# Feed-forward, retention and feed-forward layers over blocks of 256 tokens

A Trainium2 kernel in raw Bass, and a series of changes to it. Each change is traced through the code, then its result is given.

The kernel takes the tokens in blocks of 256 and pipelines three layers across rounds: round `i` runs the first feed-forward layer of block `i`, the retention of block `i - 1` and the second feed-forward layer of block `i - 2`. Each engine has its own instruction stream; `rounds` unrolls four rounds at the start and four at the end and loops over the others in pairs. In the products with weights the tensor engine multiplies fp32 operands that are split into a high and a low part, the scalar and vector engines evacuate the eight PSUM banks, and gpsimd computes inverse deviations, low parts and the spread state `state_bd`. The banks serve several uses within a round, so bank 0, for example, holds the query product, one set of scores, a state update and a transpose in turn. All order between engines comes from explicit semaphores, whose counts grow with the block number.

## The inputs

The reference program's inputs, by name, type and shape:

~~~text
L0_attn_hidden_states: float32 [1, 4096, 256]
L0_attn_rel_pos: float32 [1]
L0_attn_Wq: float32 [256, 256]
L0_attn_Wk: float32 [256, 256]
L0_attn_Wv: float32 [256, 256]
L0_attn_Wo: float32 [256, 256]
L0_ffn_W_r: float32 [256, 256]
L0_ffn_W_k: float32 [256, 256]
L0_ffn_W_v: float32 [256, 256]
L0_ffn_mu_r: float32 [256]
L0_ffn_mu_k: float32 [256]
~~~

## The kernel

This version passes the check below.

~~~python
from contextlib import ExitStack
import numpy as np
import concourse.bass as bass
from concourse import mybir
F32 = mybir.dt.float32
F32R = mybir.dt.float32r
ALU = mybir.AluOpType
ACT = mybir.ActivationFunctionType
P = 128
D = 256
G = D // P
TILES = 2
BT = TILES * P
HEADS = 8
HD = D // HEADS
HG = P // HD
EPS = 1e-5
FFN1, RET, FFN2 = 0, 1, 2
def build(nc, x_in, weights, mu_in, ident_in, decay_in, decq_in, deck_in, gstate_in, mask_in, x_out):
    tokens = x_in.shape[0]
    NB = tokens // BT
    x_blocks = x_in.rearrange("(n t p) c -> n p t c", t=TILES, p=P)
    out_blocks = x_out.rearrange("(n t p) c -> n p t c", t=TILES, p=P)
    with ExitStack() as ctx:
        def sb(name, shape, dt=F32):
            return ctx.enter_context(nc.sbuf_tensor(name, [P] + shape, dt))
        def sem(name):
            return ctx.enter_context(nc.semaphore(name))
        def sem3(name):
            return [sem(f"{name}_{s}") for s in ("ffn1", "ret", "ffn2")]
        W_R, W_K, W_V, W_Q, W_KEY, W_VAL, W_O = range(7)
        w_f32 = [sb(f"w_f32_{w}", [G, D]) for w in range(7)]
        w_hi = [sb(f"w_hi_{w}", [G, D], F32R) for w in range(7)]
        w_lo = [sb(f"w_lo_{w}", [G, D], F32R) for w in range(7)]
        mu = sb("mu", [2, G])
        ident = sb("ident", [P])
        decay = sb("decay", [HG, G, P])
        decq = sb("decq", [G, BT])
        deck = sb("deck", [BT // P, D])
        gstate = sb("gstate", [G, HD])
        mask = sb("mask", [G, HG, HD])
        exponent = sb("exponent", [TILES])
        eps = sb("eps", [TILES])
        x0 = [sb(f"x0_{k}", [TILES, D]) for k in range(2)]
        x1 = [sb(f"x1_{k}", [TILES, D]) for k in range(2)]
        x2 = [sb(f"x2_{k}", [TILES, D]) for k in range(2)]
        y = sb("y", [TILES, D])
        stats = [sb(f"stats_{s}", [TILES, 6]) for s in range(3)]
        moments = [sb(f"moments_{s}", [TILES, 2]) for s in range(3)]
        var_eps = [sb(f"var_eps_{s}", [TILES]) for s in range(3)]
        rstd = [sb(f"rstd_{s}", [TILES]) for s in range(3)]
        xn = [sb(f"xn_{s}", [TILES, D]) for s in range(3)]
        def ffn(name, shape, dt=F32):
            return {f: sb(f"{name}_{f}", shape, dt) for f in (FFN1, FFN2)}
        xnT = ffn("xnT", [G, BT + 1])
        dT = ffn("dT", [G, BT])
        xkT, xrT = ffn("xkT", [G, BT]), ffn("xrT", [G, BT])
        xk_hi, xk_lo = ffn("xk_hi", [G, BT], F32R), ffn("xk_lo", [G, BT], F32R)
        xr_hi, xr_lo = ffn("xr_hi", [G, BT], F32R), ffn("xr_lo", [G, BT], F32R)
        reluT, sqT = ffn("reluT", [G, BT]), ffn("sqT", [G, BT])
        ka_hi, ka_lo = ffn("ka_hi", [G, BT], F32R), ffn("ka_lo", [G, BT], F32R)
        rgate, gatedx = ffn("rgate", [TILES, D]), ffn("gatedx", [TILES, D])
        xa_hi, xa_lo = sb("xa_hi", [G, BT], F32R), sb("xa_lo", [G, BT], F32R)
        qT, kT = sb("qT", [G, BT]), sb("kT", [G, BT])
        vrow, krow = sb("vrow", [TILES, D]), sb("krow", [TILES, D])
        attn = sb("attn", [HG, G, TILES, P])
        state = sb("state", [G, HD])
        state_bd = sb("state_bd", [G, HG, HD])
        state_dec = sb("state_dec", [G, HD])
        o_hi, o_lo = sb("o_hi", [G, BT], F32R), sb("o_lo", [G, BT], F32R)
        bank = [ctx.enter_context(nc.psum_tensor(f"bank{b}", [P, 512], F32)) for b in range(8)]
        def halves(b):
            return bank[b][:].rearrange("p (g t) -> p g t", g=2)
        B_Q, B_KEY, B_VAL, B_KROW = 0, 1, 2, 3
        B_HID1, B_GATE1, B_T2 = 4, 5, 6
        B_SCORES = 0
        B_OUT1, B_HID2, B_GATE2 = 7, 4, 5
        B_OT, B_T1, B_TRET, B_OUT2, B_Y = 6, 1, 0, 3, 2
        B_U = (0, 7)
        B_LAST_OUT = (3, 2)
        B_T = {FFN1: B_T1, RET: B_TRET, FFN2: B_T2}
        B_HID, B_GATE, B_OUT = {FFN1: B_HID1, FFN2: B_HID2}, {FFN1: B_GATE1, FFN2: B_GATE2}, {FFN1: B_OUT1, FFN2: B_OUT2}
        w_loaded = [sem(f"w_loaded{w}") for w in range(7)]
        ident_loaded, mu_loaded = sem("ident_loaded"), sem("mu_loaded")
        tables_loaded = sem("tables_loaded")
        w_hi_ready = [sem(f"w_hi_ready{w}") for w in range(7)]
        w_lo_ready = [sem(f"w_lo_ready{w}") for w in range(7)]
        halo_zeroed, state_zeroed = sem("halo_zeroed"), sem("state_zeroed")
        exponent_set, eps_set = sem("exponent_set"), sem("eps_set")
        x0_loaded, y_stored = sem("x0_loaded"), sem("y_stored")
        stats_ready = sem3("stats_ready")
        moments_ready = sem3("moments_ready")
        var_ready = sem3("var_ready")
        rstd_ready = sem3("rstd_ready")
        xn_ready = sem3("xn_ready")
        xnT_psum = sem3("xnT_psum")
        halo_ready, xnT_ready = sem3("halo_ready"), sem3("xnT_ready")
        d_ready = sem3("d_ready")
        mixed = sem3("mixed")
        xk_hi_ready, xr_hi_ready = sem3("xk_hi_ready"), sem3("xr_hi_ready")
        xk_lo_ready = sem3("xk_lo_ready")
        xr_lo_ready = sem3("xr_lo_ready")
        hid_psum, gate_psum, out_psum = sem3("hid_psum"), sem3("gate_psum"), sem3("out_psum")
        relu_ready, gate_ready = sem3("relu_ready"), sem3("gate_ready")
        sq_ready = sem3("sq_ready")
        ka_hi_ready, ka_lo_ready = sem3("ka_hi_ready"), sem3("ka_lo_ready")
        gated = sem3("gated")
        xout_ready = sem3("xout_ready")
        xnT_half, d_half = sem3("xnT_half"), sem3("d_half")
        xk_hi_half, xk_lo_half = sem3("xk_hi_half"), sem3("xk_lo_half")
        last_out_psum, last_gated, last_y = sem("last_out_psum"), sem("last_gated"), sem("last_y")
        xa_hi_ready, xa_lo_ready = sem("xa_hi_ready"), sem("xa_lo_ready")
        q_psum, key_psum, val_psum, krow_psum = sem("q_psum"), sem("key_psum"), sem("val_psum"), sem("krow_psum")
        q_ready, key_ready, val_ready = sem("q_ready"), sem("key_ready"), sem("val_ready")
        krow_ready = sem("krow_ready")
        scores_psum = sem("scores_psum")
        attn_ready = sem("attn_ready")
        inter_done = sem("inter_done")
        u_psum = sem("u_psum")
        state_scaled = sem("state_scaled")
        state_ready = sem("state_ready")
        state_bd_ready = sem("state_bd_ready")
        y_psum = sem("y_psum")
        o_hi_ready, o_lo_ready = sem("o_hi_ready"), sem("o_lo_ready")
        def rounds(engine, one_round):
            for i in range(4):
                one_round(i, i % 2)
            with engine.Fori(2, NB // 2 - 1) as pair:
                one_round(2 * pair, 0)
                one_round(2 * pair + 1, 1)
            for i in range(NB - 2, NB + 2):
                one_round(i, i % 2)
        def active(i, lag):
            return not isinstance(i, int) or 0 <= i - lag < NB
        def first(i):
            return isinstance(i, int) and i == 0
        def second(i):
            return isinstance(i, int) and i == 1
        def last_retention(i):
            return isinstance(i, int) and i == NB
        def draining(i):
            return isinstance(i, int) and i == NB + 1
        def split(engine, w):
            engine.wait_ge(w_loaded[w], 16)
            engine.tensor_copy(w_hi[w][:], w_f32[w][:]).then_inc(w_hi_ready[w], 1)
            engine.wait_ge(w_hi_ready[w], 1)
            engine.tensor_tensor(w_lo[w][:], w_f32[w][:], w_hi[w][:].bitcast(F32), ALU.subtract).then_inc(w_lo_ready[w], 1)
        block = ctx.enter_context(nc.Block())
        @block.sync
        def _(sp):
            sp.dma_start(x0[0][:], x_blocks[0]).then_inc(x0_loaded, 16)
            for w in (W_K, W_R, W_V, W_Q, W_KEY, W_VAL, W_O):
                sp.dma_start(w_f32[w][:], weights[w].rearrange("(g p) d -> p g d", g=G)).then_inc(w_loaded[w], 16)
            sp.wait_ge(x0_loaded, 16)
            sp.dma_start(x0[1][:], x_blocks[1]).then_inc(x0_loaded, 16)
            for table, source in ((decq, decq_in), (deck, deck_in), (gstate, gstate_in), (mask, mask_in), (decay, decay_in)):
                sp.dma_start(table[:], source).then_inc(tables_loaded, 16)
            def one_round(i, k):
                if active(i, 0) and active(i, -2):
                    sp.wait_ge(xout_ready[FFN1], i + 1)
                    sp.wait_ge(x0_loaded, 16 * i + 32)
                    sp.dma_start(x0[k][:], x_blocks[i + 2]).then_inc(x0_loaded, 16)
                if active(i, 2):
                    n = i - 2
                    if draining(i):
                        for t in range(TILES):
                            sp.wait_ge(last_y, t + 1)
                            sp.dma_start(out_blocks[n][:, t, :], y[:, t, :]).then_inc(y_stored, 16)
                    else:
                        sp.wait_ge(xout_ready[FFN2], n + 1)
                        sp.dma_start(out_blocks[n], y[:]).then_inc(y_stored, 16)
            rounds(sp, one_round)
            sp.wait_ge(y_stored, 16 * (NB - 1) + 16 * TILES)
        @block.gpsimd
        def _(pool):
            pool.memset(exponent[:], -0.5).then_inc(exponent_set, 1)
            pool.memset(eps[:], EPS).then_inc(eps_set, 1)
            for s in (FFN1, FFN2):
                pool.memset(xnT[s][:, :, BT:BT + 1], 0.0).then_inc(halo_zeroed, 1)
            pool.memset(state[:], 0.0).then_inc(state_zeroed, 1)
            pool.memset(state_bd[:], 0.0).then_inc(state_zeroed, 1)
            pool.wait_ge(exponent_set, 1)
            pool.wait_ge(eps_set, 1)
            def inverse_std(s, n):
                pool.wait_ge(moments_ready[s], 2 * n + 2)
                pool.wait_ge(rstd_ready[s], n)
                pool.tensor_tensor(var_eps[s][:], moments[s][:, :, 1], eps[:], ALU.add).then_inc(var_ready[s], 1)
                pool.wait_ge(var_ready[s], n + 1)
                pool.wait_ge(xn_ready[s], 2 * n)
                pool.tensor_tensor(rstd[s][:], var_eps[s][:], exponent[:], ALU.pow).then_inc(rstd_ready[s], 1)
            def xk_low(f, n):
                pool.wait_ge(xk_hi_ready[f], n + 1)
                pool.wait_ge(hid_psum[f], n)
                pool.tensor_tensor(xk_lo[f][:], xkT[f][:], xk_hi[f][:].bitcast(F32), ALU.subtract).then_inc(xk_lo_ready[f], 1)
            def xr_low(f, n):
                pool.wait_ge(xr_hi_ready[f], n + 1)
                pool.wait_ge(gate_psum[f], n)
                pool.tensor_tensor(xr_lo[f][:], xrT[f][:], xr_hi[f][:].bitcast(F32), ALU.subtract).then_inc(xr_lo_ready[f], 1)
            def square_low(f, n):
                pool.wait_ge(sq_ready[f], n + 1)
                pool.wait_ge(ka_hi_ready[f], n + 1)
                pool.wait_ge(out_psum[f], n)
                pool.tensor_tensor(ka_lo[f][:], sqT[f][:], ka_hi[f][:].bitcast(F32), ALU.subtract).then_inc(ka_lo_ready[f], 1)
            def spread_state(c, n):
                pool.wait_ge(state_ready, 2 * n + c + 1)
                pool.wait_ge(inter_done, 2 * n + c + 1)
                pool.tensor_tensor(state_bd[:], state[:].unsqueeze(2).broadcast_to([P, G, HG, HD]),
                                   mask[:], ALU.mult).then_inc(state_bd_ready, 1)
            inverse_std(FFN1, 0)
            split(pool, W_R)
            split(pool, W_V)
            inverse_std(FFN1, 1)
            xr_low(FFN1, 0)
            split(pool, W_KEY)
            pool.wait_ge(tables_loaded, 16 * 5)
            def one_round(i, k):
                a, f2 = i - 1, i - 2
                if active(i, -1) and not first(i):
                    inverse_std(FFN1, i + 1)
                if first(i):
                    xr_low(FFN1, 1)
                elif active(i, 0) and not second(i):
                    square_low(FFN1, i)
                if active(i, 2) and not draining(i):
                    xr_low(FFN2, f2)
                if active(i, 0):
                    inverse_std(RET, i)
                if active(i, 1):
                    spread_state(0, a)
                if active(i, 2) and not draining(i) and not last_retention(i):
                    square_low(FFN2, f2)
                if active(i, 1):
                    spread_state(1, a)
                if last_retention(i):
                    square_low(FFN2, f2)
                if last_retention(i):
                    inverse_std(FFN2, a)
                if active(i, 2) and not draining(i):
                    pool.wait_ge(gated[FFN2], f2 + 1)
                    pool.wait_ge(y_stored, 16 * f2)
                    pool.tensor_tensor(y[:], x2[k][:], gatedx[FFN2][:], ALU.add).then_inc(xout_ready[FFN2], 1)
                if active(i, -1) and not first(i):
                    xk_low(FFN1, i + 1)
                if active(i, 1) and not last_retention(i):
                    inverse_std(FFN2, a)
                if active(i, -1) and not first(i):
                    xr_low(FFN1, i + 1)
            rounds(pool, one_round)
        @block.scalar
        def _(act):
            act.dma_start(ident[:], ident_in).then_inc(ident_loaded, 16)
            act.dma_start(mu[:], mu_in).then_inc(mu_loaded, 16)
            act.preload_act_table(ACT.Sigmoid)
            def evacuate_T(f, n):
                act.wait_ge(xnT_psum[f], n + 1)
                act.wait_ge(mixed[f], 4 * n)
                act.wait_ge(xnT_ready[f], n)
                act.activation(xnT[f][:, :, 0:1], xnT[f][:, :, BT:BT + 1], ACT.Copy).then_inc(halo_ready[f], 1)
                act.wait_ge(halo_ready[f], n + 1)
                act.activation(xnT[f][:, :, 1:BT + 1], halves(B_T[f]), ACT.Copy).then_inc(xnT_ready[f], 1)
            def evacuate_T_by_halves(f, n):
                act.wait_ge(xnT_psum[f], n + 1)
                act.wait_ge(mixed[f], 4 * n)
                act.wait_ge(xnT_ready[f], n)
                act.activation(xnT[f][:, :, 0:1], xnT[f][:, :, BT:BT + 1], ACT.Copy).then_inc(halo_ready[f], 1)
                act.wait_ge(halo_ready[f], n + 1)
                act.activation(xnT[f][:, 0, 1:BT + 1], halves(B_T[f])[:, 0, :], ACT.Copy).then_inc(xnT_half[f], 1)
                act.activation(xnT[f][:, 1, 1:BT + 1], halves(B_T[f])[:, 1, :], ACT.Copy).then_inc(xnT_ready[f], 1)
            def mix_high_by_halves(f, n):
                act.wait_ge(hid_psum[f], n)
                for g, done in zip(range(G), (xk_hi_half[f], xk_hi_ready[f])):
                    act.wait_ge(mixed[f], 4 * n + g + 1)
                    act.activation(xk_hi[f][:, g, :], xkT[f][:, g, :], ACT.Copy).then_inc(done, 1)
                act.wait_ge(mixed[f], 4 * n + 4)
                act.wait_ge(gate_psum[f], n)
                act.activation(xr_hi[f][:], xrT[f][:], ACT.Copy).then_inc(xr_hi_ready[f], 1)
            def mix_high(f, n):
                act.wait_ge(mixed[f], 4 * n + 2)
                act.wait_ge(hid_psum[f], n)
                act.activation(xk_hi[f][:], xkT[f][:], ACT.Copy).then_inc(xk_hi_ready[f], 1)
                act.wait_ge(mixed[f], 4 * n + 4)
                act.wait_ge(gate_psum[f], n)
                act.activation(xr_hi[f][:], xrT[f][:], ACT.Copy).then_inc(xr_hi_ready[f], 1)
            def relu(f, n):
                act.wait_ge(hid_psum[f], n + 1)
                act.wait_ge(ka_hi_ready[f], n)
                act.activation(reluT[f][:], halves(B_HID[f]), ACT.Relu).then_inc(relu_ready[f], 1)
            def square(f, n):
                act.wait_ge(relu_ready[f], n + 1)
                act.wait_ge(ka_lo_ready[f], n)
                act.activation(sqT[f][:], reluT[f][:], ACT.Square).then_inc(sq_ready[f], 1)
                act.wait_ge(out_psum[f], n)
                act.activation(ka_hi[f][:], reluT[f][:], ACT.Square).then_inc(ka_hi_ready[f], 1)
            def sigmoid(f, n):
                act.wait_ge(gate_psum[f], n + 1)
                act.wait_ge(gated[f], n)
                act.activation(rgate[f][:], halves(B_GATE[f]), ACT.Sigmoid).then_inc(gate_ready[f], 1)
            act.wait_ge(halo_zeroed, 2)
            evacuate_T_by_halves(FFN1, 0)
            mix_high_by_halves(FFN1, 0)
            def one_round(i, k):
                a, f2 = i - 1, i - 2
                if active(i, 1):
                    act.wait_ge(key_psum, a + 1)
                    act.wait_ge(scores_psum, 4 * a)
                    act.activation(kT[:], halves(B_KEY), ACT.Copy).then_inc(key_ready, 1)
                    act.wait_ge(val_psum, a + 1)
                    act.wait_ge(u_psum, 2 * a)
                    act.activation(vrow[:], halves(B_VAL), ACT.Copy).then_inc(val_ready, 1)
                if active(i, 0) and not second(i):
                    relu(FFN1, i)
                if active(i, 2) and not draining(i):
                    evacuate_T(FFN2, f2)
                if first(i):
                    square(FFN1, 0)
                    evacuate_T(FFN1, 1)
                    sigmoid(FFN1, 0)
                elif active(i, 0) and not second(i):
                    square(FFN1, i)
                    sigmoid(FFN1, i)
                if draining(i):
                    evacuate_T_by_halves(FFN2, f2)
                    mix_high_by_halves(FFN2, f2)
                elif active(i, 2):
                    mix_high(FFN2, f2)
                if active(i, 2):
                    if not last_retention(i):
                        relu(FFN2, f2)
                        square(FFN2, f2)
                        sigmoid(FFN2, f2)
                if first(i):
                    mix_high(FFN1, 1)
                    relu(FFN1, 1)
                    square(FFN1, 1)
                    sigmoid(FFN1, 1)
                elif active(i, -1):
                    evacuate_T(FFN1, i + 1)
                if active(i, 1):
                    act.wait_ge(inter_done, 2 * a + 2)
                    act.wait_ge(y_psum, a)
                    act.activation(o_hi[:], halves(B_OT), ACT.Copy).then_inc(o_hi_ready, 1)
                if last_retention(i):
                    relu(FFN2, f2)
                    square(FFN2, f2)
                    sigmoid(FFN2, f2)
                if active(i, 0):
                    act.wait_ge(xnT_psum[RET], i + 1)
                    act.wait_ge(val_psum, i)
                    act.activation(xa_hi[:], halves(B_TRET), ACT.Copy).then_inc(xa_hi_ready, 1)
                if active(i, -1) and not first(i):
                    mix_high(FFN1, i + 1)
            rounds(act, one_round)
        @block.vector
        def _(dve):
            def layer_stats(s, n, x):
                stats_count = 2 * n + 2 if isinstance(n, int) else dve.to_reg(2 * n + 2)
                dve.wait_ge(moments_ready[s], 2 * n)
                dve.wait_ge(xn_ready[s], 2 * n)
                for t in range(TILES):
                    dve.bn_stats(stats[s][:, t, :], x[:, t, :]).then_inc(stats_ready[s], 1)
                dve.wait_ge(x0_loaded, 16)
                dve.wait_ge(stats_ready[s], stats_count)
                dve.wait_ge(xn_ready[s], 2 * n)
                for t in range(TILES):
                    dve.bn_aggr(moments[s][:, t, :], stats[s][:, t, :]).then_inc(moments_ready[s], 1)
            def normalize(s, n, x):
                dve.wait_ge(rstd_ready[s], n + 1)
                dve.wait_ge(xnT_psum[s], n)
                for t in range(TILES):
                    dve.tensor_scalar(xn[s][:, t, :], x[:, t, :], moments[s][:, t, 0:1], rstd[s][:, t:t + 1],
                                      ALU.subtract, ALU.mult).then_inc(xn_ready[s], 1)
            def mix(f, n):
                dve.wait_ge(xnT_ready[f], n + 1)
                dve.wait_ge(mixed[f], 4 * n)
                dve.tensor_tensor(dT[f][:], xnT[f][:, :, 1:BT + 1], xnT[f][:, :, 0:BT], ALU.subtract).then_inc(d_ready[f], 1)
                dve.wait_ge(d_ready[f], n + 1)
                dve.wait_ge(xk_lo_ready[f], n)
                dve.wait_ge(xr_lo_ready[f], n)
                for which, out in ((1, xkT[f]), (0, xrT[f])):
                    for g in range(G):
                        dve.scalar_tensor_tensor(out=out[:, g, :], in0=dT[f][:, g, :], scalar=mu[:, which, g:g + 1],
                                                 in1=xnT[f][:, g, 0:BT], op0=ALU.mult, op1=ALU.add).then_inc(mixed[f], 1)
            def xk_low(f, n):
                dve.wait_ge(xk_hi_ready[f], n + 1)
                dve.wait_ge(hid_psum[f], n)
                dve.tensor_tensor(xk_lo[f][:], xkT[f][:], xk_hi[f][:].bitcast(F32), ALU.subtract).then_inc(xk_lo_ready[f], 1)
            def xr_low(f, n):
                dve.wait_ge(xr_hi_ready[f], n + 1)
                dve.wait_ge(gate_psum[f], n)
                dve.tensor_tensor(xr_lo[f][:], xrT[f][:], xr_hi[f][:].bitcast(F32), ALU.subtract).then_inc(xr_lo_ready[f], 1)
            def mix_by_halves(f, n):
                def mixed_half(which, out, g):
                    dve.scalar_tensor_tensor(out=out[:, g, :], in0=dT[f][:, g, :], scalar=mu[:, which, g:g + 1],
                                             in1=xnT[f][:, g, 0:BT], op0=ALU.mult, op1=ALU.add).then_inc(mixed[f], 1)
                dve.wait_ge(mixed[f], 4 * n)
                dve.wait_ge(xk_lo_ready[f], n)
                dve.wait_ge(xr_lo_ready[f], n)
                for g, (into, done) in enumerate(((xnT_half[f], d_half[f]), (xnT_ready[f], d_ready[f]))):
                    count = 1 if g == 0 else n + 1
                    dve.wait_ge(into, count)
                    dve.tensor_tensor(dT[f][:, g, :], xnT[f][:, g, 1:BT + 1], xnT[f][:, g, 0:BT], ALU.subtract).then_inc(done, 1)
                    dve.wait_ge(done, count)
                    mixed_half(1, xkT[f], g)
                dve.wait_ge(hid_psum[f], n)
                for g, (into, done) in enumerate(((xk_hi_half[f], xk_lo_half[f]), (xk_hi_ready[f], xk_lo_ready[f]))):
                    dve.wait_ge(into, 1 if g == 0 else n + 1)
                    dve.tensor_tensor(xk_lo[f][:, g, :], xkT[f][:, g, :], xk_hi[f][:, g, :].bitcast(F32), ALU.subtract).then_inc(done, 1)
                for g in range(G):
                    mixed_half(0, xrT[f], g)
            def square_low(f, n):
                dve.wait_ge(sq_ready[f], n + 1)
                dve.wait_ge(ka_hi_ready[f], n + 1)
                dve.wait_ge(out_psum[f], n)
                dve.tensor_tensor(ka_lo[f][:], sqT[f][:], ka_hi[f][:].bitcast(F32), ALU.subtract).then_inc(ka_lo_ready[f], 1)
            def add_ffn1(n, k):
                dve.wait_ge(gated[FFN1], n + 1)
                if not isinstance(n, int) or n >= 2:
                    dve.wait_ge(xout_ready[RET], n - 1)
                dve.tensor_tensor(x1[k][:], x0[k][:], gatedx[FFN1][:], ALU.add).then_inc(xout_ready[FFN1], 1)
            def gate(f, n):
                dve.wait_ge(out_psum[f], n + 1)
                dve.wait_ge(gate_ready[f], n + 1)
                dve.wait_ge(xout_ready[f], n)
                dve.scalar_tensor_tensor(out=gatedx[f][:], in0=halves(B_OUT[f]), scalar=0.5, in1=rgate[f][:],
                                         op0=ALU.mult, op1=ALU.mult).then_inc(gated[f], 1)
            def mask_scores(n, begin, end):
                for r in range(begin, end):
                    dve.wait_ge(scores_psum, 4 * n + r + 1)
                    dve.wait_ge(inter_done, 2 * n)
                    dve.tensor_tensor(attn[:, r, :, :, :], bank[B_SCORES + r][:].rearrange("p (g c i) -> p g c i", g=G, c=TILES),
                                      decay[:, r, :, :].unsqueeze(2).broadcast_to([P, G, TILES, P]), ALU.mult).then_inc(attn_ready, 1)
            def scale_state(c, n):
                dve.wait_ge(state_ready, 2 * n + c)
                dve.tensor_tensor(state_dec[:], state[:], gstate[:], ALU.mult).then_inc(state_scaled, 1)
            def update_state(c, n):
                dve.wait_ge(state_bd_ready, 2 * n + c)
                dve.wait_ge(state_scaled, 2 * n + c + 1)
                dve.wait_ge(u_psum, 2 * n + c + 1)
                dve.tensor_tensor(state[:], bank[B_U[c]][:, 0:G * HD].rearrange("p (g e) -> p g e", g=G), state_dec[:],
                                  ALU.add).then_inc(state_ready, 1)
            dve.wait_ge(x0_loaded, 16)
            layer_stats(FFN1, 0, x0[0])
            normalize(FFN1, 0, x0[0])
            split(dve, W_K)
            dve.wait_ge(mu_loaded, 16)
            mix_by_halves(FFN1, 0)
            dve.wait_ge(x0_loaded, 32)
            layer_stats(FFN1, 1, x0[1])
            split(dve, W_Q)
            normalize(FFN1, 1, x0[1])
            square_low(FFN1, 0)
            mix(FFN1, 1)
            def one_round(i, k):
                a, f2 = i - 1, i - 2
                if second(i):
                    dve.wait_ge(tables_loaded, 16 * 5)
                if active(i, 1):
                    dve.wait_ge(q_psum, a + 1)
                    dve.wait_ge(inter_done, 2 * a)
                    dve.tensor_tensor(qT[:], halves(B_Q), decq[:], ALU.mult).then_inc(q_ready, 1)
                    dve.wait_ge(krow_psum, a + 1)
                    dve.wait_ge(u_psum, 2 * a)
                    dve.tensor_tensor(krow[:], halves(B_KROW), deck[:], ALU.mult).then_inc(krow_ready, 1)
                if active(i, -1) and not first(i):
                    dve.wait_ge(x0_loaded, 16 * i + 32)
                    layer_stats(FFN1, i + 1, x0[1 - k])
                if draining(i):
                    mix_by_halves(FFN2, f2)
                    xr_low(FFN2, f2)
                elif active(i, 2):
                    mix(FFN2, f2)
                    xk_low(FFN2, f2)
                if active(i, -1) and not first(i):
                    normalize(FFN1, i + 1, x0[1 - k])
                if second(i):
                    dve.wait_ge(xout_ready[FFN1], 2)
                    layer_stats(RET, 1, x1[1])
                if active(i, 1):
                    mask_scores(a, 0, 2)
                if active(i, 0) and not second(i):
                    gate(FFN1, i)
                if active(i, 1):
                    mask_scores(a, 2, 3)
                if first(i):
                    xk_low(FFN1, 1)
                if active(i, 0) and not second(i):
                    add_ffn1(i, k)
                if active(i, 1):
                    scale_state(0, a)
                if active(i, 0) and not second(i):
                    dve.wait_ge(xout_ready[FFN1], i + 1)
                    layer_stats(RET, i, x1[k])
                if active(i, 1):
                    mask_scores(a, 3, 4)
                if active(i, 1):
                    update_state(0, a)
                if active(i, 0):
                    normalize(RET, i, x1[k])
                if first(i):
                    square_low(FFN1, 1)
                if active(i, 1):
                    scale_state(1, a)
                    update_state(1, a)
                    dve.wait_ge(o_hi_ready, a + 1)
                    dve.wait_ge(y_psum, a)
                    dve.tensor_tensor(o_lo[:], halves(B_OT), o_hi[:].bitcast(F32), ALU.subtract).then_inc(o_lo_ready, 1)
                if active(i, 0):
                    dve.wait_ge(xa_hi_ready, i + 1)
                    dve.wait_ge(val_psum, i)
                    dve.tensor_tensor(xa_lo[:], halves(B_TRET), xa_hi[:].bitcast(F32), ALU.subtract).then_inc(xa_lo_ready, 1)
                if first(i):
                    gate(FFN1, 1)
                    add_ffn1(1, 1)
                    split(dve, W_VAL)
                    split(dve, W_O)
                if draining(i):
                    square_low(FFN2, f2)
                if draining(i):
                    dve.wait_ge(gate_ready[FFN2], f2 + 1)
                    dve.wait_ge(xout_ready[FFN2], f2)
                    dve.wait_ge(y_stored, 16 * f2)
                    for t in range(TILES):
                        dve.wait_ge(last_out_psum, t + 1)
                        dve.scalar_tensor_tensor(out=gatedx[FFN2][:, t, :], in0=halves(B_LAST_OUT[t])[:, t, :], scalar=0.5,
                                                 in1=rgate[FFN2][:, t, :], op0=ALU.mult, op1=ALU.mult).then_inc(last_gated, 1)
                        dve.wait_ge(last_gated, t + 1)
                        dve.tensor_tensor(y[:, t, :], x2[k][:, t, :], gatedx[FFN2][:, t, :], ALU.add).then_inc(last_y, 1)
                elif active(i, 2) and not last_retention(i):
                    gate(FFN2, f2)
                if active(i, -1) and not first(i):
                    mix(FFN1, i + 1)
                if active(i, 1):
                    dve.wait_ge(y_psum, a + 1)
                    if not isinstance(i, int) or a >= 2:
                        dve.wait_ge(xout_ready[FFN2], a - 1)
                    dve.tensor_tensor(x2[1 - k][:], halves(B_Y), x1[1 - k][:], ALU.add).then_inc(xout_ready[RET], 1)
                    dve.wait_ge(xout_ready[RET], a + 1)
                    layer_stats(FFN2, a, x2[1 - k])
                    normalize(FFN2, a, x2[1 - k])
                    if last_retention(i):
                        gate(FFN2, f2)
            rounds(dve, one_round)
        @block.tensor
        def _(pe):
            def transpose_T(s, n):
                pe.wait_ge(xn_ready[s], 2 * n + 2)
                out = halves(B_T[s])
                for g in range(G):
                    for t in range(TILES):
                        mm = pe.transpose(out[:, g, t * P:(t + 1) * P], xn[s][:, t, g * P:(g + 1) * P], ident[:])
                mm.then_inc(xnT_psum[s], 1)
            def product_T(b, w, hi, lo):
                for m in range(G):
                    cols = slice(m * P, (m + 1) * P)
                    passes = [(w_hi[w], hi), (w_lo[w], hi), (w_hi[w], lo)]
                    for j, (g, (wt, xt)) in enumerate([(g, p) for g in range(G) for p in passes]):
                        mm = pe.matmul(halves(b)[:, m, :], wt[:, g, cols], xt[:, g, :], start=(j == 0), stop=(j == 5))
                return mm
            def product_rows(b, w, hi, lo, begin=0, end=TILES):
                for t in range(begin, end):
                    cols = slice(t * P, (t + 1) * P)
                    passes = [(hi, w_hi[w]), (hi, w_lo[w]), (lo, w_hi[w])]
                    for j, (g, (xt, wt)) in enumerate([(g, p) for g in range(G) for p in passes]):
                        mm = pe.matmul(halves(b)[:, t, :], xt[:, g, cols], wt[:, g, :], start=(j == 0), stop=(j == 5))
                return mm
            def hidden(f, n):
                pe.wait_ge(xk_hi_ready[f], n + 1)
                pe.wait_ge(xk_lo_ready[f], n + 1)
                product_T(B_HID[f], W_K, xk_hi[f], xk_lo[f]).then_inc(hid_psum[f], 1)
            def hidden_by_halves(f, n):
                for g in range(G):
                    pe.wait_ge(xk_hi_half[f], 1)
                    pe.wait_ge(xk_lo_half[f], 1)
                    if g == 1:
                        pe.wait_ge(xk_hi_ready[f], n + 1)
                        pe.wait_ge(xk_lo_ready[f], n + 1)
                    for m in range(G):
                        cols = slice(m * P, (m + 1) * P)
                        for j, (wt, xt) in enumerate([(w_hi[W_K], xk_hi[f]), (w_lo[W_K], xk_hi[f]), (w_hi[W_K], xk_lo[f])]):
                            mm = pe.matmul(halves(B_HID[f])[:, m, :], wt[:, g, cols], xt[:, g, :],
                                           start=(g == 0 and m == 0 and j == 0), stop=(g == 1 and j == 2), skip_group_check=True)
                mm.then_inc(hid_psum[f], 1)
            def gate(f, n, begin=0, end=TILES):
                if begin == 0:
                    pe.wait_ge(xr_hi_ready[f], n + 1)
                    pe.wait_ge(xr_lo_ready[f], n + 1)
                mm = product_rows(B_GATE[f], W_R, xr_hi[f], xr_lo[f], begin, end)
                if end == TILES:
                    mm.then_inc(gate_psum[f], 1)
            def ffn_out(f, n):
                pe.wait_ge(ka_hi_ready[f], n + 1)
                pe.wait_ge(ka_lo_ready[f], n + 1)
                product_rows(B_OUT[f], W_V, ka_hi[f], ka_lo[f]).then_inc(out_psum[f], 1)
            GROUPS = G * TILES
            def scores(n, begin, end):
                for group in range(begin, end):
                    g, c = group // TILES, group % TILES
                    for r in range(HG):
                        rows = slice(r * HD, (r + 1) * HD)
                        mm = pe.matmul(bank[B_SCORES + r][:, group * P:(group + 1) * P],
                                       kT[rows, g, c * P:(c + 1) * P], qT[rows, g, c * P:(c + 1) * P],
                                       start=True, stop=True)
                        if group == GROUPS - 1:
                            mm.then_inc(scores_psum, 1)
            def inter(c, n, first):
                pe.wait_ge(state_bd_ready, 2 * n + c)
                for g in range(G):
                    mm = pe.matmul(halves(B_OT)[:, g, c * P:(c + 1) * P], state_bd[:, g, :, :].rearrange("p h e -> p (h e)"),
                                   qT[:, g, c * P:(c + 1) * P], start=(first and g == 0), stop=not first,
                                   skip_group_check=True)
                mm.then_inc(inter_done, 1)
            def outer(c, n):
                for g in range(G):
                    for r in range(HG):
                        cols = slice(g * P + r * HD, g * P + (r + 1) * HD)
                        mm = pe.matmul(bank[B_U[c]][r * HD:(r + 1) * HD, g * HD:(g + 1) * HD], krow[:, c, cols],
                                       vrow[:, c, cols], start=True, stop=True, skip_group_check=True)
                mm.then_inc(u_psum, 1)
            def keep_warm(b, count):
                for _ in range(count):
                    pe.matmul(bank[b][:, 0:D], w_hi[W_K][:, 0, 0:P], w_hi[W_K][:, 0, :], start=True, stop=True)
            def weight_split(w):
                pe.wait_ge(w_hi_ready[w], 1)
                pe.wait_ge(w_lo_ready[w], 1)
            pe.wait_ge(ident_loaded, 16)
            transpose_T(FFN1, 0)
            def one_round(i, k):
                a, f2 = i - 1, i - 2
                if first(i):
                    pe.wait_ge(w_hi_ready[W_K], 1)
                    keep_warm(B_Y, 24)
                    weight_split(W_K)
                if second(i):
                    pe.wait_ge(state_zeroed, 2)
                if active(i, 1):
                    pe.wait_ge(xa_lo_ready, a + 1)
                    if second(i):
                        weight_split(W_Q)
                    product_T(B_Q, W_Q, xa_hi, xa_lo).then_inc(q_psum, 1)
                    if active(i, 0):
                        pe.wait_ge(xnT_ready[FFN1], i + 1)
                    if second(i):
                        weight_split(W_KEY)
                    product_T(B_KEY, W_KEY, xa_hi, xa_lo).then_inc(key_psum, 1)
                    pe.wait_ge(xout_ready[RET], a)
                    if second(i):
                        weight_split(W_VAL)
                    product_rows(B_VAL, W_VAL, xa_hi, xa_lo).then_inc(val_psum, 1)
                    pe.wait_ge(key_ready, a + 1)
                    if active(i, 2):
                        pe.wait_ge(gated[FFN2], f2)
                    for c in range(TILES):
                        for g in range(G):
                            mm = pe.transpose(halves(B_KROW)[:, c, g * P:(g + 1) * P], kT[:, g, c * P:(c + 1) * P], ident[:])
                    mm.then_inc(krow_psum, 1)
                if active(i, 0) and not second(i):
                    if active(i, 2):
                        pe.wait_ge(gate_ready[FFN2], f2)
                    if first(i):
                        hidden_by_halves(FFN1, 0)
                    else:
                        hidden(FFN1, i)
                if first(i):
                    transpose_T(FFN1, 1)
                    weight_split(W_R)
                if active(i, 2):
                    pe.wait_ge(o_lo_ready, f2 + 1)
                    transpose_T(FFN2, f2)
                if active(i, 0) and not second(i):
                    gate(FFN1, i, 0, 1)
                if active(i, 1):
                    pe.wait_ge(q_ready, a + 1)
                    pe.wait_ge(val_ready, a + 1)
                    pe.wait_ge(krow_ready, a + 1)
                    scores(a, 0, 1)
                if active(i, 0) and not second(i):
                    gate(FFN1, i, 1, TILES)
                if first(i):
                    weight_split(W_V)
                if active(i, 1):
                    if second(i) or last_retention(i):
                        keep_warm(B_HID2, 8)
                    scores(a, 1, GROUPS)
                if active(i, 0) and not second(i):
                    if active(i, 1):
                        pe.wait_ge(state_ready, 2 * a)
                    ffn_out(FFN1, i)
                if first(i):
                    keep_warm(B_Y, 12)
                    pe.wait_ge(gate_ready[FFN1], 1)
                    hidden(FFN1, 1)
                    gate(FFN1, 1)
                if active(i, 2):
                    if active(i, 0):
                        pe.wait_ge(gate_ready[FFN1], i + 1)
                    else:
                        pe.wait_ge(gate_ready[FFN2], f2)
                    if draining(i):
                        keep_warm(B_KEY, 16)
                        hidden_by_halves(FFN2, f2)
                        gate(FFN2, f2)
                    elif not last_retention(i):
                        hidden(FFN2, f2)
                        gate(FFN2, f2)
                if active(i, 1):
                    if active(i, 2):
                        pe.wait_ge(xnT_ready[FFN2], f2 + 1)
                    inter(0, a, True)
                    pe.wait_ge(attn_ready, 4 * a + 1)
                    outer(0, a)
                if active(i, -1) and not first(i):
                    if active(i, 1):
                        pe.wait_ge(attn_ready, 4 * a + 2)
                    transpose_T(FFN1, i + 1)
                if active(i, 1):
                    if last_retention(i):
                        keep_warm(B_HID2, 4)
                    for c in range(TILES):
                        for g in range(G):
                            for r in range(HG):
                                if c == 0 and g == 0:
                                    pe.wait_ge(attn_ready, 4 * a + r + 1)
                                mm = pe.matmul(halves(B_OT)[r * HD:(r + 1) * HD, g, c * P:(c + 1) * P],
                                               vrow[:, c, g * P + r * HD:g * P + (r + 1) * HD], attn[:, r, g, c, :],
                                               start=False, stop=(c == 0), skip_group_check=True)
                    if active(i, 0):
                        pe.wait_ge(gated[FFN1], i + 1)
                    inter(1, a, False)
                    outer(1, a)
                if active(i, 0):
                    if active(i, 1):
                        pe.wait_ge(state_ready, 2 * a + 1)
                    transpose_T(RET, i)
                if first(i):
                    pe.wait_ge(gated[FFN1], 1)
                    ffn_out(FFN1, 1)
                if last_retention(i):
                    hidden(FFN2, f2)
                elif active(i, 2):
                    if not active(i, 1):
                        pe.wait_ge(gated[FFN2], f2)
                        pe.wait_ge(ka_hi_ready[FFN2], f2 + 1)
                        pe.wait_ge(ka_lo_ready[FFN2], f2 + 1)
                        for t in range(TILES):
                            product_rows(B_LAST_OUT[t], W_V, ka_hi[FFN2], ka_lo[FFN2], t, t + 1).then_inc(last_out_psum, 1)
                    else:
                        ffn_out(FFN2, f2)
                if active(i, 1):
                    pe.wait_ge(o_lo_ready, a + 1)
                    if second(i):
                        weight_split(W_O)
                    product_rows(B_Y, W_O, o_hi, o_lo).then_inc(y_psum, 1)
                if last_retention(i):
                    gate(FFN2, f2)
                    ffn_out(FFN2, f2)
            rounds(pe, one_round)
def tables():
    gamma = (1.0 - 2.0 ** (-5.0 - np.arange(HEADS))).astype(np.float64)
    head = np.arange(HEADS).reshape(G, HG)
    i = np.arange(P)
    diff = i[None, :] - i[:, None]
    lower = (diff >= 0) * gamma[:, None, None] ** (P - 1 - i)[:, None]
    decay = np.stack([np.stack([lower[head[g, r]] for g in range(G)], 1) for r in range(HG)], 1)
    by_partition = np.repeat(head.T, HD, 0)
    decq = np.tile(gamma[by_partition][:, :, None] ** (i + 1 - P), (1, 1, TILES)) * HD ** -0.5
    by_column = np.repeat(np.arange(HEADS), HD)
    deck = np.repeat((gamma[by_column][None, :] ** (P - 1 - i)[:, None])[:, None, :], TILES, 1)
    gstate = np.repeat((gamma[by_partition] ** P)[:, :, None], HD, 2)
    own = (np.arange(P)[:, None, None] // HD == np.arange(HG)[None, :, None]) * np.ones((1, 1, HD))
    mask = own[:, None, :, :] * gstate[:, :, None, :]
    return [np.ascontiguousarray(t, dtype=np.float32) for t in (np.eye(P), decay, decq, deck, gstate, mask)]
def kernel(L0_attn_hidden_states, L0_attn_rel_pos, L0_attn_Wq, L0_attn_Wk, L0_attn_Wv, L0_attn_Wo,
           L0_ffn_W_r, L0_ffn_W_k, L0_ffn_W_v, L0_ffn_mu_r, L0_ffn_mu_k):
    import concourse.bacc as bacc
    from concourse.bass_utils import run_bass_kernel_spmd
    shape = L0_attn_hidden_states.shape
    x = np.ascontiguousarray(L0_attn_hidden_states).reshape(-1, D)
    weights = [np.ascontiguousarray(w) for w in (np.asarray(L0_ffn_W_r).T, np.asarray(L0_ffn_W_k).T, np.asarray(L0_ffn_W_v).T,
                                                 L0_attn_Wq, L0_attn_Wk, L0_attn_Wv, L0_attn_Wo)]
    mu = np.stack([np.asarray(L0_ffn_mu_r).reshape(G, P), np.asarray(L0_ffn_mu_k).reshape(G, P)])
    mu = np.ascontiguousarray(mu.transpose(2, 0, 1))
    arrays = {"x": x, "mu": mu}
    arrays.update({f"w{n}": w for n, w in enumerate(weights)})
    arrays.update(dict(zip(("ident", "decay", "decq", "deck", "gstate", "mask"), tables())))
    nc = bacc.Bacc("TRN2", target_bir_lowering=False, num_devices=1)
    aps = {n: nc.dram_tensor(f"in_{n}", a.shape, mybir.dt.from_np(a.dtype), kind="ExternalInput").ap() for n, a in arrays.items()}
    out = nc.dram_tensor("x_out", x.shape, F32, kind="ExternalOutput").ap()
    build(nc, aps["x"], [aps[f"w{n}"] for n in range(7)], aps["mu"], aps["ident"], aps["decay"], aps["decq"],
          aps["deck"], aps["gstate"], aps["mask"], out)
    r = run_bass_kernel_spmd(nc, [{f"in_{n}": a for n, a in arrays.items()}], core_ids=[0])
    return np.asarray(r.results[0]["x_out"]).reshape(shape)
~~~

## The check

Each version is built for the chip and then run in the instruction-level simulator with its race detector on. The run must end, and the outputs must be finite and agree with the reference within bounds. A version can fail by a data race (a PSUM bank conflict among them), a semaphore race, a deadlock, NaN or inf, wrong values, a read of memory that it has not written, or a refusal by the build. The simulator fills memory that was never written with NaN and refuses most reads of bytes that still belong to an earlier tile.

## Change 1, to the kernel above

~~~diff
--- before.py
+++ after.py
@@ -669,7 +669,6 @@
                 if active(i, 0) and not second(i):
                     gate(FFN1, i, 0, 1)
                 if active(i, 1):
-                    pe.wait_ge(q_ready, a + 1)
                     pe.wait_ge(val_ready, a + 1)
                     pe.wait_ge(krow_ready, a + 1)
                     scores(a, 0, 1)
~~~

The tensor engine no longer waits on `q_ready` before `scores(a, 0, 1)`, leaving the `val_ready` and `krow_ready` waits there. Two things are to be checked: whether `krow_ready` reaching `a + 1` guarantees that this round's `qT` is completely written, and whether the vector engine's read of `halves(B_Q)` has ended before `scores` writes bank `B_SCORES`.

In every round with `active(i, 1)` the vector engine runs the multiply of `halves(B_Q)` by `decq` into `qT`, and after it `dve.tensor_tensor(krow[:], halves(B_KROW), deck[:], ALU.mult).then_inc(krow_ready, 1)`. Each runs once a round, so count `a + 1` on `krow_ready` is this round's `krow`, with this round's `qT` ahead of it. The Trainium skill's page "PSUM — Partial Sum Buffer" states that the vector queue is strict FIFO and that an increment attached to an engine instruction fires on its completion. The kept `pe.wait_ge(krow_ready, a + 1)` therefore covers `qT` for `scores` and for the later `inter`. No other line waits on `q_ready`.

`B_Q` and `B_SCORES` are both 0, and `scores` writes banks 0 to 3. Bank 0 is read by the `qT` multiply and bank 3 by the `krow` multiply, and both have ended when `krow_ready` is `a + 1`. Banks 1 and 2 are read by the scalar copies into `kT` and then `vrow`; the second carries `val_ready`, which is still awaited. All four banks are free when `scores` starts.

Verdict: it passes the check.

Result: the version passed the check.

## Change 2, on top of change 1

~~~diff
--- before.py
+++ after.py
@@ -38,7 +38,7 @@
         decq = sb("decq", [G, BT])
         deck = sb("deck", [BT // P, D])
         gstate = sb("gstate", [G, HD])
-        mask = sb("mask", [G, HG, HD])
+        mask = sb("mask", [HG, HD])
         exponent = sb("exponent", [TILES])
         eps = sb("eps", [TILES])
         x0 = [sb(f"x0_{k}", [TILES, D]) for k in range(2)]
@@ -61,7 +61,7 @@
         ka_hi, ka_lo = ffn("ka_hi", [G, BT], F32R), ffn("ka_lo", [G, BT], F32R)
         rgate, gatedx = ffn("rgate", [TILES, D]), ffn("gatedx", [TILES, D])
         xa_hi, xa_lo = sb("xa_hi", [G, BT], F32R), sb("xa_lo", [G, BT], F32R)
-        qT, kT = sb("qT", [G, BT]), sb("kT", [G, BT])
+        qT, kT, qdT = sb("qT", [G, BT]), sb("kT", [G, BT]), sb("qdT", [G, BT])
         vrow, krow = sb("vrow", [TILES, D]), sb("krow", [TILES, D])
         attn = sb("attn", [HG, G, TILES, P])
         state = sb("state", [G, HD])
@@ -112,6 +112,7 @@
         xa_hi_ready, xa_lo_ready = sem("xa_hi_ready"), sem("xa_lo_ready")
         q_psum, key_psum, val_psum, krow_psum = sem("q_psum"), sem("key_psum"), sem("val_psum"), sem("krow_psum")
         q_ready, key_ready, val_ready = sem("q_ready"), sem("key_ready"), sem("val_ready")
+        qd_ready = sem("qd_ready")
         krow_ready = sem("krow_ready")
         scores_psum = sem("scores_psum")
         attn_ready = sem("attn_ready")
@@ -205,7 +206,7 @@
                 pool.wait_ge(state_ready, 2 * n + c + 1)
                 pool.wait_ge(inter_done, 2 * n + c + 1)
                 pool.tensor_tensor(state_bd[:], state[:].unsqueeze(2).broadcast_to([P, G, HG, HD]),
-                                   mask[:], ALU.mult).then_inc(state_bd_ready, 1)
+                                   mask[:].unsqueeze(1).broadcast_to([P, G, HG, HD]), ALU.mult).then_inc(state_bd_ready, 1)
             inverse_std(FFN1, 0)
             split(pool, W_R)
             split(pool, W_V)
@@ -215,6 +216,10 @@
             pool.wait_ge(tables_loaded, 16 * 5)
             def one_round(i, k):
                 a, f2 = i - 1, i - 2
+                if active(i, 1):
+                    pool.wait_ge(q_ready, a + 1)
+                    pool.wait_ge(inter_done, 2 * a)
+                    pool.tensor_tensor(qdT[:], qT[:], decq[:], ALU.mult).then_inc(qd_ready, 1)
                 if active(i, -1) and not first(i):
                     inverse_std(FFN1, i + 1)
                 if first(i):
@@ -301,8 +306,11 @@
             def one_round(i, k):
                 a, f2 = i - 1, i - 2
                 if active(i, 1):
+                    act.wait_ge(q_psum, a + 1)
+                    act.wait_ge(scores_psum, 4 * a)
+                    act.wait_ge(qd_ready, a)
+                    act.activation(qT[:], halves(B_Q), ACT.Copy, scale=HD ** -0.5).then_inc(q_ready, 1)
                     act.wait_ge(key_psum, a + 1)
-                    act.wait_ge(scores_psum, 4 * a)
                     act.activation(kT[:], halves(B_KEY), ACT.Copy).then_inc(key_ready, 1)
                     act.wait_ge(val_psum, a + 1)
                     act.wait_ge(u_psum, 2 * a)
@@ -702,6 +710,7 @@
                         hidden(FFN2, f2)
                         gate(FFN2, f2)
                 if active(i, 1):
+                    pe.wait_ge(qd_ready, a + 1)
                     if active(i, 2):
                         pe.wait_ge(xnT_ready[FFN2], f2 + 1)
                     inter(0, a, True)
@@ -758,15 +767,14 @@
     head = np.arange(HEADS).reshape(G, HG)
     i = np.arange(P)
     diff = i[None, :] - i[:, None]
-    lower = (diff >= 0) * gamma[:, None, None] ** (P - 1 - i)[:, None]
+    lower = np.where(diff >= 0, gamma[:, None, None] ** np.maximum(diff, 0), 0.0)
     decay = np.stack([np.stack([lower[head[g, r]] for g in range(G)], 1) for r in range(HG)], 1)
     by_partition = np.repeat(head.T, HD, 0)
-    decq = np.tile(gamma[by_partition][:, :, None] ** (i + 1 - P), (1, 1, TILES)) * HD ** -0.5
+    decq = np.tile(gamma[by_partition][:, :, None] ** (i + 1), (1, 1, TILES))
     by_column = np.repeat(np.arange(HEADS), HD)
     deck = np.repeat((gamma[by_column][None, :] ** (P - 1 - i)[:, None])[:, None, :], TILES, 1)
     gstate = np.repeat((gamma[by_partition] ** P)[:, :, None], HD, 2)
-    own = (np.arange(P)[:, None, None] // HD == np.arange(HG)[None, :, None]) * np.ones((1, 1, HD))
-    mask = own[:, None, :, :] * gstate[:, :, None, :]
+    mask = (np.arange(P)[:, None, None] // HD == np.arange(HG)[None, :, None]) * np.ones((1, 1, HD))
     return [np.ascontiguousarray(t, dtype=np.float32) for t in (np.eye(P), decay, decq, deck, gstate, mask)]
 def kernel(L0_attn_hidden_states, L0_attn_rel_pos, L0_attn_Wq, L0_attn_Wk, L0_attn_Wv, L0_attn_Wo,
            L0_ffn_W_r, L0_ffn_W_k, L0_ffn_W_v, L0_ffn_mu_r, L0_ffn_mu_k):
~~~

The change adds `qdT`, a scalar-engine write of `qT` and a gpsimd multiply by `decq`, and redistributes the decay factors among the tables. Two things are to be checked: whether every write of `qT` and increment of `q_ready` in a round is ordered with the readers of `qT`, and whether the operand that `inter` reads carries exactly the decay that the new `decq` and `mask` require.

In a retention round the scalar engine now copies `halves(B_Q)` into `qT` and increments `q_ready`, while the vector engine still runs `dve.tensor_tensor(qT[:], halves(B_Q), decq[:], ALU.mult).then_inc(q_ready, 1)`. In round 1, `a` is 0: the scalar waits are `q_psum` at 1, `scores_psum` at 0 and `qd_ready` at 0, and the vector waits are `tables_loaded`, `q_psum` at 1 and `inter_done` at 0. The same `q_psum` increment releases both. The latest scalar instruction that the vector engine has waited for is the copy that brings `xa_hi_ready` to 1, which stands just ahead of the new one. So two engines read bank 0 on all 128 partitions unordered, which the Trainium skill's page "PSUM — Partial Sum Buffer" lists as a collision, reads against reads included.

Both also write `qT`, and `inter` still reads `qT`; no line reads `qdT`. With `mask` stripped of `gamma ** P`, `inter` needs `HD ** -0.5` times `gamma ** (i + 1)`, and each write supplies only one factor. Those faults come later: each instruction reads bank 0 before it writes `qT`, and `inter` follows.

Verdict: it fails with a data race.

Result: the version failed with a data race.

~~~text
PsumBankConflict: PSUM bank conflict (core 0): DVE READ(bank0) and the earlier Activation READ(bank0) both use PSUM bank 0, partitions 0-31, and nothing orders them: the earlier instruction is Activation instruction #22 and engine DVE is only synchronized with Activation instructions through #21. Two engines may not access one 2048-byte PSUM bank within the same 32-partition quadrant at the same time, reads included and whether or not their bytes overlap (here partitions 0-127 on Activation and 0-127 on DVE): the bank is one single-ported RAM per partition and the hardware does not arbitrate. On trn2 the NEFF runs to completion and NRT reports TRAINIUM_NC_ERROR_TYPE_PSUM_COLLISION (NRT_EXEC_COMPLETED_WITH_ERR, code 1004), a colliding read can return corrupted data and a colliding Activation or DVE write is mostly dropped; measured for every pairing of a PE write, an Activation read or write and a DVE read or write in one block, clean across quadrants and across banks. Order the two with a semaphore wait, or put them on different banks. (neuron-cc's scheduler fences such pairs, in a pass concourse does not run; Tile serializes the accesses to each PSUM bank.)
[cut]
~~~

## Change 3, on top of change 1

~~~diff
--- before.py
+++ after.py
@@ -38,7 +38,7 @@
         decq = sb("decq", [G, BT])
         deck = sb("deck", [BT // P, D])
         gstate = sb("gstate", [G, HD])
-        mask = sb("mask", [G, HG, HD])
+        mask = sb("mask", [HG, HD])
         exponent = sb("exponent", [TILES])
         eps = sb("eps", [TILES])
         x0 = [sb(f"x0_{k}", [TILES, D]) for k in range(2)]
@@ -61,7 +61,7 @@
         ka_hi, ka_lo = ffn("ka_hi", [G, BT], F32R), ffn("ka_lo", [G, BT], F32R)
         rgate, gatedx = ffn("rgate", [TILES, D]), ffn("gatedx", [TILES, D])
         xa_hi, xa_lo = sb("xa_hi", [G, BT], F32R), sb("xa_lo", [G, BT], F32R)
-        qT, kT = sb("qT", [G, BT]), sb("kT", [G, BT])
+        qT, kT, qdT = sb("qT", [G, BT]), sb("kT", [G, BT]), sb("qdT", [G, BT])
         vrow, krow = sb("vrow", [TILES, D]), sb("krow", [TILES, D])
         attn = sb("attn", [HG, G, TILES, P])
         state = sb("state", [G, HD])
@@ -112,6 +112,7 @@
         xa_hi_ready, xa_lo_ready = sem("xa_hi_ready"), sem("xa_lo_ready")
         q_psum, key_psum, val_psum, krow_psum = sem("q_psum"), sem("key_psum"), sem("val_psum"), sem("krow_psum")
         q_ready, key_ready, val_ready = sem("q_ready"), sem("key_ready"), sem("val_ready")
+        qd_ready = sem("qd_ready")
         krow_ready = sem("krow_ready")
         scores_psum = sem("scores_psum")
         attn_ready = sem("attn_ready")
@@ -205,7 +206,7 @@
                 pool.wait_ge(state_ready, 2 * n + c + 1)
                 pool.wait_ge(inter_done, 2 * n + c + 1)
                 pool.tensor_tensor(state_bd[:], state[:].unsqueeze(2).broadcast_to([P, G, HG, HD]),
-                                   mask[:], ALU.mult).then_inc(state_bd_ready, 1)
+                                   mask[:].unsqueeze(1).broadcast_to([P, G, HG, HD]), ALU.mult).then_inc(state_bd_ready, 1)
             inverse_std(FFN1, 0)
             split(pool, W_R)
             split(pool, W_V)
@@ -215,6 +216,10 @@
             pool.wait_ge(tables_loaded, 16 * 5)
             def one_round(i, k):
                 a, f2 = i - 1, i - 2
+                if active(i, 1):
+                    pool.wait_ge(q_ready, a + 1)
+                    pool.wait_ge(inter_done, 2 * a)
+                    pool.tensor_tensor(qdT[:], qT[:], decq[:], ALU.mult).then_inc(qd_ready, 1)
                 if active(i, -1) and not first(i):
                     inverse_std(FFN1, i + 1)
                 if first(i):
@@ -301,8 +306,11 @@
             def one_round(i, k):
                 a, f2 = i - 1, i - 2
                 if active(i, 1):
+                    act.wait_ge(q_psum, a + 1)
+                    act.wait_ge(scores_psum, 4 * a)
+                    act.wait_ge(qd_ready, a)
+                    act.activation(qT[:], halves(B_Q), ACT.Copy, scale=HD ** -0.5).then_inc(q_ready, 1)
                     act.wait_ge(key_psum, a + 1)
-                    act.wait_ge(scores_psum, 4 * a)
                     act.activation(kT[:], halves(B_KEY), ACT.Copy).then_inc(key_ready, 1)
                     act.wait_ge(val_psum, a + 1)
                     act.wait_ge(u_psum, 2 * a)
@@ -455,9 +463,6 @@
                 if second(i):
                     dve.wait_ge(tables_loaded, 16 * 5)
                 if active(i, 1):
-                    dve.wait_ge(q_psum, a + 1)
-                    dve.wait_ge(inter_done, 2 * a)
-                    dve.tensor_tensor(qT[:], halves(B_Q), decq[:], ALU.mult).then_inc(q_ready, 1)
                     dve.wait_ge(krow_psum, a + 1)
                     dve.wait_ge(u_psum, 2 * a)
                     dve.tensor_tensor(krow[:], halves(B_KROW), deck[:], ALU.mult).then_inc(krow_ready, 1)
@@ -606,7 +611,7 @@
                 pe.wait_ge(state_bd_ready, 2 * n + c)
                 for g in range(G):
                     mm = pe.matmul(halves(B_OT)[:, g, c * P:(c + 1) * P], state_bd[:, g, :, :].rearrange("p h e -> p (h e)"),
-                                   qT[:, g, c * P:(c + 1) * P], start=(first and g == 0), stop=not first,
+                                   qdT[:, g, c * P:(c + 1) * P], start=(first and g == 0), stop=not first,
                                    skip_group_check=True)
                 mm.then_inc(inter_done, 1)
             def outer(c, n):
@@ -702,6 +707,7 @@
                         hidden(FFN2, f2)
                         gate(FFN2, f2)
                 if active(i, 1):
+                    pe.wait_ge(qd_ready, a + 1)
                     if active(i, 2):
                         pe.wait_ge(xnT_ready[FFN2], f2 + 1)
                     inter(0, a, True)
@@ -758,15 +764,14 @@
     head = np.arange(HEADS).reshape(G, HG)
     i = np.arange(P)
     diff = i[None, :] - i[:, None]
-    lower = (diff >= 0) * gamma[:, None, None] ** (P - 1 - i)[:, None]
+    lower = np.where(diff >= 0, gamma[:, None, None] ** np.maximum(diff, 0), 0.0)
     decay = np.stack([np.stack([lower[head[g, r]] for g in range(G)], 1) for r in range(HG)], 1)
     by_partition = np.repeat(head.T, HD, 0)
-    decq = np.tile(gamma[by_partition][:, :, None] ** (i + 1 - P), (1, 1, TILES)) * HD ** -0.5
+    decq = np.tile(gamma[by_partition][:, :, None] ** (i + 1), (1, 1, TILES))
     by_column = np.repeat(np.arange(HEADS), HD)
     deck = np.repeat((gamma[by_column][None, :] ** (P - 1 - i)[:, None])[:, None, :], TILES, 1)
     gstate = np.repeat((gamma[by_partition] ** P)[:, :, None], HD, 2)
-    own = (np.arange(P)[:, None, None] // HD == np.arange(HG)[None, :, None]) * np.ones((1, 1, HD))
-    mask = own[:, None, :, :] * gstate[:, :, None, :]
+    mask = (np.arange(P)[:, None, None] // HD == np.arange(HG)[None, :, None]) * np.ones((1, 1, HD))
     return [np.ascontiguousarray(t, dtype=np.float32) for t in (np.eye(P), decay, decq, deck, gstate, mask)]
 def kernel(L0_attn_hidden_states, L0_attn_rel_pos, L0_attn_Wq, L0_attn_Wk, L0_attn_Wv, L0_attn_Wo,
            L0_ffn_W_r, L0_ffn_W_k, L0_ffn_W_v, L0_ffn_mu_r, L0_ffn_mu_k):
~~~

The scaled query copy moves to the scalar engine, gpsimd builds a decayed copy `qdT` for `inter`, and the decay tables are refactored. Two things are to be checked: whether the waits ahead of `scores` order it after the scalar engine's write of `qT`, and whether the new `decq`, `decay` and `mask` give `scores` and `inter` the same overall decay as before.

The scalar queue holds the copies into `qT`, `kT` and `vrow` in that order, reading banks 0, 1 and 2. That queue is strict FIFO and an attached increment fires on completion, so `pe.wait_ge(val_ready, a + 1)` puts `scores` behind all three. `krow_ready` covers the vector read of bank 3. Rewriting `qT` is held by `act.wait_ge(scores_psum, 4 * a)`, four increments per block, and `act.wait_ge(qd_ready, a)`, so both earlier readers are done. For `qdT`, gpsimd waits for `q_ready` at `a + 1` and `inter_done` at `2 * a`, two increments per block, and `inter` waits for `qd_ready` at `a + 1`. The new `q_ready` wait cannot stall gpsimd for good: the query product and the `qT` copy stand first in their engines' rounds and need only work of earlier rounds.

For a key at `j` and a query at `i`, the old factors in `attn` were `gamma ** (i + 1 - P)` and `gamma ** (P - 1 - j)`, whose product is `gamma ** (i - j)`. The new `decay` holds that power directly, and `qT` keeps `HD ** -0.5`. For `inter`, the old `decq` and the `gamma ** P` in `mask` gave `gamma ** (i + 1)`; the new `decq` is that power and `mask` is 0 or 1. The old `own` did not depend on `g`, so the broadcast over `G` matches.

Verdict: it passes the check.

Result: the version passed the check.

## Change 4, on top of change 3

~~~diff
--- before.py
+++ after.py
@@ -306,11 +306,8 @@
             def one_round(i, k):
                 a, f2 = i - 1, i - 2
                 if active(i, 1):
-                    act.wait_ge(q_psum, a + 1)
+                    act.wait_ge(key_psum, a + 1)
                     act.wait_ge(scores_psum, 4 * a)
-                    act.wait_ge(qd_ready, a)
-                    act.activation(qT[:], halves(B_Q), ACT.Copy, scale=HD ** -0.5).then_inc(q_ready, 1)
-                    act.wait_ge(key_psum, a + 1)
                     act.activation(kT[:], halves(B_KEY), ACT.Copy).then_inc(key_ready, 1)
                     act.wait_ge(val_psum, a + 1)
                     act.wait_ge(u_psum, 2 * a)
~~~

The change removes the scalar engine's scaled copy of `B_Q` into `qT`, with its `q_psum` and `qd_ready` waits and its `q_ready` increment. Two things are to be checked: whether gpsimd's wait for `q_ready` at `a + 1` is met by some increment in every round, and whether `qT` holds the current round's query when `scores` reads it.

The removed `act.activation(qT[:], halves(B_Q), ACT.Copy, scale=HD ** -0.5).then_inc(q_ready, 1)` was the only line that incremented `q_ready`, and the only writer of `qT`. In round 1, `a` is 0 and gpsimd's first instruction waits for `q_ready` at 1; the count stays 0. Gpsimd parks there, `qdT` is never written and `qd_ready` stays 0, so `pe.wait_ge(qd_ready, a + 1)` ahead of `inter` could never pass either.

The tensor engine reaches `scores(a, 0, 1)` before that wait. What it needs in round 1 comes from elsewhere: `state_zeroed` at 2 from before the rounds, `xa_lo_ready` at 1 from round 0, the weight splits, `xnT_ready[FFN1]` at 2, then `key_ready` and `val_ready` at 1 from the scalar copies and `krow_ready` at 1 from the vector engine. None of these waits on gpsimd's round 1. The first `scores` matmul then takes `qT[rows, g, c * P:(c + 1) * P]` as its moving operand, and no instruction has written that buffer. The read of unwritten memory comes first, because a deadlock needs every engine to have stopped while the tensor engine can still run.

Verdict: it reads memory that it has not written, or goes out of bounds.

Result: the version read memory that it had not written, or went out of bounds.

~~~text
RuntimeError: Attempt to read data for sbuf tensor qT (id: 88) accessed memory that's uninitialized
~~~
